# Expert-tile tail: one more unrolled turn, and a new schedule of scatters and sends on the Pool queue paced by tile progress

A Trainium2 kernel in raw Bass, reviewed for correctness before it was run.

## The reference

~~~python
import numpy as np
import jax
import jax.numpy as jnp
def _softmax(x, axis=-1):
    return jax.nn.softmax(x, axis=axis)
def _gelu(x):
    return jax.nn.gelu(x, approximate=True)
def _silu(x):
    return jax.nn.silu(x)
def _sigmoid(x):
    return jax.nn.sigmoid(x)
def _layernorm(x, axis=-1, eps=1e-05):
    m = jnp.mean(x, axis=axis, keepdims=True)
    v = jnp.var(x, axis=axis, keepdims=True)
    return (x - m) / jnp.sqrt(v + eps)
def _scatter_add(tgt, idx, src, axis=0):
    return tgt.at[idx].add(src)
def _segment_sum(src, seg, n):
    return jax.ops.segment_sum(src, seg, n)
kernel_name = 'mk_adaln_d1_jaxref_r8_ad3f20'
def setup_inputs(seed: int=0):
    np.random.seed(seed)
    _w = jnp.asarray
    def _L0_attn_setup():
        import jax, jax.numpy as jnp
        import numpy as np
        NUM_HEADS = 16
        LN_EPS = 1e-05
        key = jax.random.key(seed)
        ks = jax.random.split(key, 5)
        B, S, E = (4, 128, 128)
        x = jax.random.normal(ks[0], (B, S, E), dtype=jnp.float32)
        Wq = jax.random.normal(ks[1], (E, E), dtype=jnp.float32) * E ** (-0.5)
        Wk = jax.random.normal(ks[2], (E, E), dtype=jnp.float32) * E ** (-0.5)
        Wv = jax.random.normal(ks[3], (E, E), dtype=jnp.float32) * E ** (-0.5)
        Wo = jax.random.normal(ks[4], (E, E), dtype=jnp.float32) * E ** (-0.5)
        gamma = jnp.ones((E,), dtype=jnp.float32)
        beta = jnp.zeros((E,), dtype=jnp.float32)
        return {'x': x, 'Wq': Wq, 'Wk': Wk, 'Wv': Wv, 'Wo': Wo, 'gamma': gamma, 'beta': beta}
    _L0_attn_in = _L0_attn_setup()
    def _L0_ffn_setup():
        import jax, jax.numpy as jnp
        import numpy as np
        E, K = (8, 2)
        key = jax.random.key(seed)
        ks = jax.random.split(key, 5)
        B, S, H, I = (2, 128, 128, 512)
        scale_h = 1.0 / np.sqrt(H)
        scale_i = 1.0 / np.sqrt(I)
        return {'hidden_states': jax.random.normal(ks[0], (B, S, H), jnp.float32), 'conf_w': jax.random.normal(ks[1], (E, H), jnp.float32) * 0.1 * scale_h, 'conf_b': jnp.zeros((E,), jnp.float32), 'gate_w': jax.random.normal(ks[2], (E, I, H), jnp.float32) * scale_h, 'up_w': jax.random.normal(ks[3], (E, I, H), jnp.float32) * scale_h, 'down_w': jax.random.normal(ks[4], (E, H, I), jnp.float32) * scale_i, 'wealth': jnp.ones((E,), jnp.float32)}
    _L0_ffn_in = _L0_ffn_setup()
    _L0_c = _w((lambda *s: np.random.randn(*s).astype(np.float32) * 0.05)(8, 128))
    _L0_wmod = _w((lambda *s: np.random.randn(*s).astype(np.float32) * 0.05)(128, 6 * 128) * 128 ** (-0.5))
    _d = {'L0_attn_x': _L0_attn_in['x'], 'L0_attn_Wq': _L0_attn_in['Wq'], 'L0_attn_Wk': _L0_attn_in['Wk'], 'L0_attn_Wv': _L0_attn_in['Wv'], 'L0_attn_Wo': _L0_attn_in['Wo'], 'L0_attn_gamma': _L0_attn_in['gamma'], 'L0_attn_beta': _L0_attn_in['beta'], 'L0_ffn_conf_w': _L0_ffn_in['conf_w'], 'L0_ffn_conf_b': _L0_ffn_in['conf_b'], 'L0_ffn_gate_w': _L0_ffn_in['gate_w'], 'L0_ffn_up_w': _L0_ffn_in['up_w'], 'L0_ffn_down_w': _L0_ffn_in['down_w'], 'L0_ffn_wealth': _L0_ffn_in['wealth'], 'L0_c': _L0_c, 'L0_wmod': _L0_wmod}
    _x0 = _d['L0_attn_x']
    _d['L0_attn_x'] = jax.random.normal(jax.random.fold_in(jax.random.key(seed), 1), (8, 512, 128), dtype=_x0.dtype)
    del _x0
    return _d
def reference(L0_attn_x, L0_attn_Wq, L0_attn_Wk, L0_attn_Wv, L0_attn_Wo, L0_attn_gamma, L0_attn_beta, L0_ffn_conf_w, L0_ffn_conf_b, L0_ffn_gate_w, L0_ffn_up_w, L0_ffn_down_w, L0_ffn_wealth, L0_c, L0_wmod):
    def _L0_attn_ref(x, Wq, Wk, Wv, Wo, gamma, beta):
        import jax, jax.numpy as jnp
        import numpy as np
        NUM_HEADS = 16
        LN_EPS = 1e-05
        B, S, E = x.shape
        H = NUM_HEADS
        D = E // H
        scale = 1.0 / D ** 0.5
        q = x @ Wq.T
        k = x @ Wk.T * scale
        v = x @ Wv.T
        qh = q.reshape(B, S, H, D)
        kh = k.reshape(B, S, H, D)
        qk = jnp.einsum('bthd,bshd->bhts', qh, kh)
        causal = jnp.tril(jnp.ones((S, S), dtype=bool))
        qk = jnp.where(causal, qk, -jnp.inf)
        attn = jax.nn.softmax(qk, axis=-1)
        vh = v.reshape(B, S, D, H)
        qkv = jnp.einsum('bsdh,bhts->bthd', vh, attn)
        qkv = qkv.reshape(B, S, E)
        mu = jnp.mean(qkv, axis=-1, keepdims=True)
        var = jnp.mean(jnp.square(qkv - mu), axis=-1, keepdims=True)
        ln = (qkv - mu) * jax.lax.rsqrt(var + LN_EPS) * gamma + beta
        return ln @ Wo.T
    def _L0_ffn_ref(hidden_states, conf_w, conf_b, gate_w, up_w, down_w, wealth):
        import jax, jax.numpy as jnp
        import numpy as np
        E, K = (8, 2)
        x = hidden_states
        confidences = jax.nn.sigmoid(jnp.einsum('bsh,eh->bse', x, conf_w) + conf_b)
        bids = confidences * wealth
        top_bids, selected_experts = jax.lax.top_k(bids, K)
        sorted_bids = -jnp.sort(-bids, axis=-1)
        payments = jnp.broadcast_to(sorted_bids[..., K:K + 1], top_bids.shape)
        routing_weights = jax.nn.softmax(top_bids, axis=-1)
        combine = jnp.sum(jax.nn.one_hot(selected_experts, E, dtype=x.dtype) * routing_weights[..., None], axis=2)
        def ffn(gw, uw, dw):
            g = jnp.einsum('bsh,ih->bsi', x, gw)
            u = jnp.einsum('bsh,ih->bsi', x, uw)
            return jnp.einsum('bsi,hi->bsh', jax.nn.silu(g) * u, dw)
        expert_out = jax.vmap(ffn)(gate_w, up_w, down_w)
        output = jnp.einsum('ebsh,bse->bsh', expert_out, combine)
        return output
    x = L0_attn_x
    mod = (_silu(L0_c) @ L0_wmod).reshape(L0_c.shape[0], 6, 1, -1)
    sa, ca, ga, sb, cb, gb = (mod[:, 0], mod[:, 1], mod[:, 2], mod[:, 3], mod[:, 4], mod[:, 5])
    ga = (2 * (ga >= 0) - 1) * jnp.maximum(jnp.abs(ga), 0.25)
    gb = (2 * (gb >= 0) - 1) * jnp.maximum(jnp.abs(gb), 0.25)
    h = _layernorm(x, axis=-1) * (1 + ca) + sa
    x = x + ga * _L0_attn_ref(h, L0_attn_Wq, L0_attn_Wk, L0_attn_Wv, L0_attn_Wo, L0_attn_gamma, L0_attn_beta)
    h = _layernorm(x, axis=-1) * (1 + cb) + sb
    x = x + gb * _L0_ffn_ref(h, L0_ffn_conf_w, L0_ffn_conf_b, L0_ffn_gate_w, L0_ffn_up_w, L0_ffn_down_w, L0_ffn_wealth)
    return x
_drawn_inputs = setup_inputs
def setup_inputs(seed=0):
    import zlib
    import numpy as np
    out = dict(_drawn_inputs(seed))
    spreads = {'L0_attn_gamma': (1.0, 0.2),
     'L0_attn_beta': (0.0, 0.33),
     'L0_ffn_conf_b': (0.0, 0.1),
     'L0_ffn_wealth': (1.0, 0.2)}
    factors = {}
    for name, (base, spread) in spreads.items():
        noise = np.random.default_rng([zlib.crc32(name.encode()), seed]).standard_normal(out[name].shape)
        drawn = base * np.exp(spread * noise) if base else spread * noise
        out[name] = jnp.asarray(drawn.astype(out[name].dtype))
    for name, factor in factors.items():
        out[name] = (out[name] * factor).astype(out[name].dtype)
    return out
~~~

## The kernel before

This version passed the check below.

Parts that the change does not touch are left out, as marked.

~~~python
from contextlib import ExitStack
import concourse.bass as bass
from concourse import mybir
ALU = mybir.AluOpType
ACT = mybir.ActivationFunctionType
AX = mybir.AxisListType
F32 = mybir.dt.float32
BF16 = mybir.dt.bfloat16
I32 = mybir.dt.int32
P = 128
B = 8
S = 512
E = 128
H = 16
D = E // H
TB = S // P
G = 4
J = H // G
NT = B * TB
PARTS = 3
MPARTS = 2
KROWS = D * PARTS * PARTS
KALL = MPARTS + KROWS
TRIO = 3
KMASK = KALL + -(-P // TRIO)
SPAN = 50
FAINT = -24
PAT = 64
STEPS = B * G
SOFTMAX_SCALE = float(D) ** -0.5
EPS = 1e-5
BIG = -1.0e30
NAT = 11
UNITS = 10
NBANKS, TBANKS = 4, 2
CHUNKS = (0, 1, 3, 2)
NX = 8
FF = 512
FC = FF // P
REGION = B * S + P
ROW = 132
TOK = B * S
FTILES = (2 * TOK) // P + NX - 1
PAIR = 2 * TB
YROWS = 2 * TOK + 2 * NX * P + TB
XROWS = NX * REGION + NX * P
U = 6
TURNS = -(-FTILES // U)
LAST = FTILES - U * (TURNS - 1)
LINKS = 27
HEAD = 5
FULL_B = 5
N1 = U * HEAD
N2 = FTILES - N1
HEAD_ALL = HEAD + 2
N_ALL = U * HEAD_ALL
Y = 2 * U
assert N1 * P <= 2 * S * FULL_B - NX * (P - 1)
C_TOK, C_E0, C_W0, C_W1 = 128, 129, 130, 131
def nat_blocks(k):
    if k < 4:
        return [(0, k, 3, 512)]
    if k < 8:
        return [(0, k - 4, 2, 384)]
    if k < 10:
        return [(0, 2 * (k - 8), 1, 256), (256, 2 * (k - 8) + 1, 1, 256)]
    return [(P * j, j, 0, P) for j in range(J)]
def exp_blocks(u):
    if u < J:
        return [(0, u, 0)]
    if u < 2 * J:
        return [(0, u - J, 1), (384, u - J, 3)]
    return [(0, 2 * (u - 2 * J), 2), (256, 2 * (u - 2 * J) + 1, 2)]
def probs_block(sb):
    return {0: (0, 512, J), 1: (512 * J, 512, 2 * J), 3: (512 * J + 384, 512, 2 * J), 2: (1024 * J, 256, UNITS)}[sb]
def freed_by(unit, units, banks):
    return banks if unit >= banks else units - max(u for u in range(units) if u % banks == unit) + unit
def adaln_attention_moe(nc, x, cT, wmod, wqT, wkT, wvT, woT, gamma, beta,
                        confT, conf_b, wealth, gateT, upT, downT, out):
    qd = nc.dram_tensor("q_parts_dram", [B * H, PARTS, D, S], BF16, kind="Internal").ap()
    kd = nc.dram_tensor("k_parts_dram", [B * H, D, PARTS, S], BF16, kind="Internal").ap()
    xd = nc.dram_tensor("dispatched", [XROWS, ROW], F32, kind="Internal").ap()
    yd = nc.dram_tensor("expert_out", [YROWS, E], F32, kind="Internal").ap()
    with ExitStack() as ctx:
        def sb(name, shape, dt=F32):
            return ctx.enter_context(nc.sbuf_tensor(name, shape, dt))
        sems = {}
        def sem(name):
            sems[name] = ctx.enter_context(nc.semaphore(name))
            return sems[name]
        psN = ctx.enter_context(nc.psum_tensor("psN", [P, NBANKS, 512], F32))
        psT = ctx.enter_context(nc.psum_tensor("psT", [P, TBANKS, 512], F32))
        psO = ctx.enter_context(nc.psum_tensor("psO", [P, 512], F32))
        psM = ctx.enter_context(nc.psum_tensor("psM", [P, 512], F32))
        xall = sb("xall", [P, B, TB, E])
        qst_all = sb("qst_all", [P, G, J, S], BF16)
        kst_all = sb("kst_all", [P, G, J, S], BF16)
        qst = [qst_all[:, g] for g in range(G)]
        kst = [kst_all[:, g] for g in range(G)]
        probs = sb("probs", [P, 2, UNITS * 512])
        vaug = sb("vaug", [P, TB, H, 32])
        vtmp = sb("vtmp", [P, TB, H, D])
        qparts = sb("qparts", [P, PARTS, S], BF16)
        kparts = sb("kparts", [P, PARTS, S], BF16)
        qres = sb("qres", [P, S])
        kres = sb("kres", [P, S])
        hT = sb("hT", [P, S])
        xn = sb("xn", [P, TB, E])
        oT = sb("oT", [P, S])
        on = sb("on", [P, TB, E])
        onn = sb("onn", [P, TB, E])
        lnT = sb("lnT", [P, S])
        proj = sb("proj", [P, TB, E])
        rec = sb("rec", [P, TB, J])
        negm = sb("negm", [P, 2, J, TB])
        mparts = sb("mparts", [P, MPARTS, J, TB], BF16)
        mrow = sb("mrow", [MPARTS * J * TB, P], BF16)
        st = sb("st", [P, TB, 6])
        mv = sb("mv", [P, B, TB, 2])
        vare = sb("vare", [P, B, TB])
        rstd = sb("rstd", [P, B, TB])
        shiftX = sb("shiftX", [P, B, TB])
        stO = sb("stO", [P, TB, 6])
        mvO = sb("mvO", [P, TB, 2])
        vareO = sb("vareO", [P, TB])
        rstdO = sb("rstdO", [P, TB])
        shift2, shiftO = (sb(n, [P, TB]) for n in ("shift2", "shiftO"))
        neghalf = sb("neghalf", [P, B, TB])
        identf = sb("identf", [P, P])
        identb = sb("identb", [P, P], BF16)
# ... lines 131 to 166 left out
        en = sb("en", [P, TB, NX])
        bids, masked_b, t2, t3, first, second, both = (
            sb(n, [P, TB, NX]) for n in ("bids", "masked_b", "t2", "t3", "first", "second", "both"))
        taken = sb("taken", [P, TB + 1, NX])
        tok = sb("tok", [P, NT])
# ... lines 172 to 206 left out
        xg_in = [sem(f"xg_in{i}") for i in range(U)]
        xgT_full, xgT_ready, ew_ready, g_full, u_full, sg_ready, hh_ready = (
            sem("xgT_full"), sem("xgT_ready"), sem("ew_ready"), sem("g_full"), sem("u_full"), sem("sg_ready"),
            sem("hh_ready"))
        y_full, dsc_chain, y_ready = sem("y_full"), sem("dsc_chain"), sem("y_ready")
        y_out = [sem(f"y_out{i}") for i in range(Y)]
        yp_in = [sem(f"yp_in{i}") for i in range(B)]
# ... lines 214 to 232 left out
        nat_full, nat_done = sem("nat_full"), sem("nat_done")
        m_chain, m_parts, mT_full, m_row = sem("m_chain"), sem("m_parts"), sem("mT_full"), sem("m_row")
        m_in = [sem(f"m_in{g}") for g in range(G)]
        t_full, exp_done = sem("t_full"), sem("exp_done")
        pv_done, oT_ready, og_full, og_rec, og_done = (
            sem("pv_done"), sem("oT_ready"), sem("og_full"), sem("og_rec"), sem("og_done"))
        so_chain, rso_chain, rso_ready, onn_ready = sem("so_chain"), sem("rso_chain"), sem("rso_ready"), sem("onn_ready")
        lnT_full, lnT_ready, wo_full, proj_ready, x1_ready = (
            sem("lnT_full"), sem("lnT_ready"), sem("wo_full"), sem("proj_ready"), sem("x1_ready"))
        out_done = sem("out_done")
        banks = [psN[:, i] for i in range(NBANKS)] + [psT[:, i] for i in range(TBANKS)]
        psG, psU, psX = banks[0:2], banks[2:4], banks[5][:, 0:P]
        psY = psO[:, 0:E]
        psF = banks[0:4]
        abs8, clamp8, sign8 = (probs[0:B, 1, i * 4 * E:(i + 1) * 4 * E].rearrange("p (i e) -> p i e", i=4)
                               for i in range(3))
        wm = probs[:, 0, 0:6 * E]
        rowsel = down_w[0:B, NX - 2:NX].rearrange("p e c f -> p (e c f)").rearrange("p (b t) -> p b t", b=B)
        space_p = [probs[:, 1, :], 0]
        space_w = [probs[:, 0, :], 0]
        space_k = [kst_all[:].rearrange("p g j s -> p (g j s)").bitcast(F32), 0]
        space_x = [xn[:].rearrange("p n e -> p (n e)"), 0]
        space_q = [qst_all[:].rearrange("p g j s -> p (g j s)").bitcast(F32), 0]
        def carve(space, *shape):
            n = 1
            for d in shape:
                n *= d
            v = space[0][:, space[1]:space[1] + n]
            space[1] += n
            if len(shape) == 1:
                return v
            names = "abc"[:len(shape)]
            return v.rearrange("p (" + " ".join(names) + ") -> p " + " ".join(names),
                               **dict(zip(names, shape)))
        sg, hh = ([carve(space_p, FF) for _ in range(2)] for _ in range(2))
        ew = [carve(space_w, 2, FF) for _ in range(2)]
        xgT = [carve(space_p, P) for _ in range(2)]
        passed_by, tile_used, tile_row, tile_e = (carve(space_x, n) for n in (N2 * NX, N2, N2, FTILES))
        over_thr = passed_by[:, 0:NX * NT].rearrange("p (e i) -> p e i", e=NX)
        xg = [carve(space_k, ROW) for _ in range(U)]
        ysb = [carve(space_k, E) for _ in range(Y)]
        padrows = carve(space_q, 2 * NX, ROW)
        rows_last = carve(space_k, TB, ROW)
        def h_bank(b):
            return psT[:, 0] if isinstance(b, int) and b == B - 2 else psM
        def k_bank(b):
            return psT[:, 0] if isinstance(b, int) and b == 0 else psM
        mod_bank = psT[0:B, 1]
        def rows_of(b):
            return rows_last if b == B - 1 else rows[b % 2]
        yp = [probs[:, b // 4, b % 4 * 2 * TB * E:(b % 4 + 1) * 2 * TB * E].rearrange("p (k n e) -> p k n e", k=2, n=TB)
              for b in range(B)]
        def slots_of(b):
            return slots_last if b == B - 1 else slots[b % 2]
        def dispatched_before(eng, b):
            for i in range(2):
                eng.wait_ge(dispatched[i], 16 * 2 * TB * len(range(i, b, 2)))
        passed = {e: sem(f"passed_{e}") for e in ("sp", "pe", "dve", "pool")}
        def hold(name, eng, s, value):
            eng.wait_ge(s, value)
            if not isinstance(value, int):
                eng.sem_inc(passed[name], 1)
        def step_at(b, g, n):
            return b + (g + n) // G, (g + n) % G
        def has_earlier(b):
            return not (isinstance(b, int) and b == 0)
        def there(b, g, n):
            return not isinstance(b, int) or 0 <= G * b + g + n < STEPS
        def has_batch(b):
            return not isinstance(b, int) or 0 <= b < B
        EARLY = 4
        FILL_LOAD, FILL_UNIT, FILL_MAX = 12, 4, 12
        LATER = {0: 4, 1: 5, 2: 6, 4: 7}
        SCATTERS = ((3, 0), (3, 4), (3, 8), (0, 3), (0, 9), (1, 2), (1, 9), (2, 4))
        IN_LAST = sum(g == G - 1 for g, _ in SCATTERS)
        IN_TAIL = (1, 3, 5, 7, 9)
        NEXT_TAIL = (12, 13, 14, 15, 16, 17, 18, 19)
        LAST_TAIL = (19, 20, 21, 21, 22, 23, 24, 25)
        NO_SEND = (13, 15, 17, 19, 21, 23, 25)
        TWO_SENDS = (26, 28, 30, 32, 34, 36, 38)
        def all_steps(step):
            for s in range(STEPS):
                step(s // G, s % G)
        def y_at(i, u):
            if isinstance(i, int) and i < HEAD_ALL:
                return (U * i + u) % Y, (U * i + u) // Y
            return u, i + (len(range(u, N_ALL, Y)) - HEAD_ALL)
        def pairs_in(eng, first):
            for u in range(Y):
                sent = len(range(u, N_ALL, Y))
                if u < U:
                    sent += TURNS - HEAD_ALL - (u >= LAST)
                eng.wait_ge(y_out[u], 16 * sent)
            for b in range(first, B, 2):
                eng.dma_start(yp[b].rearrange("p k n e -> p (k n e)"),
                              yd[b * P * PAIR:(b + 1) * P * PAIR, :].rearrange("(p r) e -> p (r e)", r=PAIR)
                              ).then_inc(yp_in[b], 16)
        block = ctx.enter_context(nc.Block())
        @block.sync
        def _(sp):
            def x_load(b):
                sp.dma_start(xall[:, b], x[b].rearrange("(n p) e -> p n e", p=P)).then_inc(x_in[b], 16)
            def max_zero(g):
                sp.dma_start(qst[g][0:MPARTS].rearrange("p j (n t) -> p (j n) t", t=P),
                             zero_b[0:MPARTS].unsqueeze(1).broadcast_to([MPARTS, J * TB, P])).then_inc(st_in[g], 16)
            sp.dma_start(cs[:], cT).then_inc(c_in, 16)
            x_load(0)
            sp.dma_start(wm, wmod).then_inc(wm_in, 16)
            for dst, src in ((wq, wqT), (wk, wkT), (wv, wvT), (wo, woT)):
                sp.dma_start(dst[:], src).then_inc(w_in, 16)
            sp.dma_start(gam[:], gamma).then_inc(w_in, 16)
            sp.dma_start(bet[:], beta).then_inc(w_in, 16)
            sp.wait_ge(zeroed, 5)
            sp.wait_ge(ones_set, 1)
            sp.dma_start(kst_all[0:MPARTS].rearrange("p g j (n t) -> p (g j n) t", t=P),
                         ones_b[:].unsqueeze(1).broadcast_to([MPARTS, H * TB, P])).then_inc(ones_in, 16)
            for g in range(G):
                max_zero(g)
            x_load(1)
            sp.dma_start(conf_w[:], confT).then_inc(fc_in, 16)
            sp.dma_start(confb[:], conf_b).then_inc(fc_in, 16)
            sp.dma_start(wealth_bc[:], wealth.broadcast_to([P, NX])).then_inc(fc_in, 16)
            for b in range(2, 4):
                x_load(b)
            def q_out(b, i, ready):
                sp.wait_ge(ready, b + 1)
                sp.dma_start(qd[b * H:(b + 1) * H, i], qparts[:, i, :]).then_inc(qk_out, 16)
            def k_out(b, i, ready):
                sp.wait_ge(ready, b + 1)
                sp.dma_start(kd[b * H:(b + 1) * H, :, i].rearrange("h d t -> (h d) t"), kparts[:, i, :]).then_inc(qk_out, 16)
            def stacks_in(b, g):
                max_zero(g)
                parts_in(b, g)
            def parts_in(b, g):
                heads = slice(b * H + g * J, b * H + (g + 1) * J)
                q_rows = qd[heads].rearrange("j a d t -> (a d) j t")
                k_rows = kd[heads].rearrange("j d b t -> (d b) j t")
                for i in range(PARTS):
                    sp.dma_start(qst[g][MPARTS + i:KALL:PARTS], q_rows).then_inc(st_in[g], 16)
                    sp.dma_start(kst[g][MPARTS + i * D * PARTS:MPARTS + (i + 1) * D * PARTS], k_rows).then_inc(st_in[g], 16)
            def max_rows(b, g):
                hold("sp", sp, m_row, 4 * b + g + 1)
                for a in range(MPARTS):
                    sp.dma_start(qst[g][a:a + 1].rearrange("p j (n t) -> p (j n) t", t=P),
                                 mrow[a * J * TB:(a + 1) * J * TB, :]).then_inc(m_in[g], 16)
            def step(b, g):
                if there(b, g, -1) and there(b, g, 3):
                    if g == 1:
                        hold("sp", sp, qk_out, 96 * (b + 2))
                    hold("sp", sp, t_full, UNITS * (4 * b + g))
                    stacks_in(*step_at(b, g, 3))
                if there(b, g, 1):
                    max_rows(*step_at(b, g, 1))
                if g == 0 and has_batch(b + 1):
                    for i in range(PARTS):
# ... lines 388 to 428 left out
            for j in range(N1):
                tile_in(*divmod(j, U))
                if N1 - 7 <= j < N1 - 3:
                    pads_out_of(2 * (j - N1 + 7))
# ... lines 433 to 436 left out
            for j in range(N1, N_ALL):
                tile_in(*divmod(j, U))
            with sp.Fori(HEAD_ALL, TURNS - 1) as i:
                for u in range(U):
                    tile_in(i, u)
# ... lines 442 to 449 left out
        def _(pe):
# ... lines 451 to 546 left out
            def experts(b):
                if h_bank(b) is psM:
                    take((z_ready, b + 1))
                else:
                    pe.wait_ge(h2T_ready, b + 1)
                pe.matmul(h_bank(b)[:, 0:TB * NX], onesrow[:], confb[:].unsqueeze(1).broadcast_to([1, TB, NX]),
# ... lines 553 to 557 left out
            def rank(b):
                if h_bank(b) is psM:
                    take((r_chain, LINKS * b + 21))
                else:
                    pe.wait_ge(z_ready, b + 1)
                pe.wait_ge(taken_chain, 5 * b + 6)
# ... lines 564 to 823 left out
            L = B - 1
# ... lines 825 to 852 left out
            def gate_up(i, u):
                j, par = U * i + u, u % 2
                pe.wait_ge(xgT_ready, j + 1)
                if isinstance(i, int) and j == 0:
                    pe.wait_ge(ew_first, 1)
                else:
                    pe.wait_ge(ew_ready, j)
                if not (isinstance(i, int) and j < 2):
                    pe.wait_ge(hh_ready, j - 1)
                for half, bank, full in ((0, psG, g_full), (1, psU, u_full)):
                    for c in range(FC):
                        mm = pe.matmul(bank[par][:, c * P:(c + 1) * P], ew[par][:, half, c * P:(c + 1) * P], xgT[par],
                                       start=True, stop=True)
                    mm.then_inc(full, 1)
            def down(i, u):
# ... lines 868 to 870 left out
                if not (isinstance(i, int) and j == 0):
                    pe.wait_ge(y_ready, j)
                for c in range(FC):
                    mm = pe.matmul(psY, hh[par][:, c * P:(c + 1) * P], down_w[:, bass.ds(e, 1), c, :],
                                   start=(c == 0), stop=(c == FC - 1))
                mm.then_inc(y_full, 1)
            def at(i, u):
                return i + u // U, u % U
            def turn(i, last=False):
                for u in range(LAST if last else U):
                    if not (last and u == LAST - 1):
                        turn_in(*at(i, u + 1))
# ... lines 883 to 887 left out
            for j in range(N1):
                turn_in(*divmod(j + 1, U))
                gate_up(*divmod(j, U))
                between(j)
                if j > 0:
                    down(*divmod(j - 1, U))
            pe.wait_ge(tiles_ready, 2)
            for i in range(HEAD, HEAD_ALL):
                turn(i)
            with pe.Fori(HEAD_ALL, TURNS - 1) as i:
                turn(i)
            turn(TURNS - 1, last=True)
            down(TURNS - 1, LAST - 1)
        @block.scalar
        def _(act):
# ... lines 903 to 952 left out
            def place_v(b):
                act.wait_ge(v_tmp, b + 1)
                if isinstance(b, int) and b == 0:
                    act.wait_ge(vaug_set, 2)
                else:
                    act.wait_ge(pv_done, 16 * b)
                nc.scalar.activation(vaug[:, :, :, 0:D], vtmp[:], ACT.Copy).then_inc(v_ready, 1)
            def keep_max(b, g):
                act.wait_ge(mT_full, 4 * b + g + 1)
                s = 4 * b + g
                if not (isinstance(b, int) and s == 0):
                    pb, pg = (b, g - 1) if g else (b - 1, G - 1)
                    act.wait_ge(m_in[pg], 16 * MPARTS * (pb + 1))
                nc.scalar.activation(mrow[:], psM[:].bitcast(BF16)[0:MPARTS * J * TB, 0:P], ACT.Copy).then_inc(m_row, 1)
# ... lines 967 to 989 left out
            def keep_z(b):
                act.wait_ge(z_full, b + 1)
                if has_earlier(b):
                    act.wait_ge(r_chain, LINKS * (b - 1) + 1 if isinstance(b, int) else LINKS * b)
                nc.scalar.activation(en[:].rearrange("p n e -> p (n e)"), h_bank(b)[:, 0:TB * NX], ACT.Exp, scale=-1.0
                                     ).then_inc(z_ready, 1)
# ... lines 996 to 1127 left out
            L = B - 1
# ... lines 1129 to 1145 left out
            def keep_weights(i, u):
                j, par = U * i + u, u % 2
                e = act.value_load(tile_w_i[0:1, bass.ds(j, 1)], min_val=0, max_val=NX - 1)
                if not (isinstance(i, int) and j < 2):
                    act.wait_ge(u_full, j - 1)
                nc.scalar.activation(ew[par][:].rearrange("p k f -> p (k f)"),
                                     gu_w[:, bass.ds(e, 1)].rearrange("p o k f -> p (o k f)"), ACT.Copy).then_inc(ew_ready, 1)
            def silu(i, u):
                j, par = U * i + u, u % 2
                act.wait_ge(g_full, j + 1)
                if not (isinstance(i, int) and j < 2):
                    act.wait_ge(hh_ready, j - 1)
                nc.scalar.activation(sg[par], psG[par], ACT.Silu).then_inc(sg_ready, 1)
            def at(i, u):
                return i + u // U, u % U
            def turn(i, last=False):
                for u in range(LAST if last else U):
                    if not (last and u == LAST - 1):
                        keep_weights(*at(i, u + 1))
# ... lines 1165 to 1168 left out
            for j in range(N1):
                if j == N1 - 1:
                    act.wait_ge(tiles_ready, 2)
                keep_weights(*divmod(j + 1, U))
                silu(*divmod(j, U))
                between(j)
            for i in range(HEAD, HEAD_ALL):
                turn(i)
            with act.Fori(HEAD_ALL, TURNS - 1) as i:
                turn(i)
            turn(TURNS - 1, last=True)
# ... lines 1180 to 1187 left out
        def _(dve):
            V = nc.vector
# ... lines 1190 to 1271 left out
            def over(ap, shape):
                return ap.unsqueeze(2).broadcast_to(shape)
            grid = [P, TB, NX]
            def route(b, i):
                def done(n):
                    hold("dve", dve, r_chain, LINKS * b + n)
                def last(ins):
                    ins.then_inc(r_chain, 1)
                slot = h_bank(b)[:, 0:TB * NX].rearrange("p (n e) -> p n e", n=TB)
                if i == 0:
                    hold("dve", dve, z_ready, b + 1)
# ... lines 1283 to 1286 left out
                if i == 2:
                    done(2)
                    last(V.tensor_tensor(bids[:], t3[:], wealth_bc[:].unsqueeze(1).broadcast_to(grid), ALU.mult))
                for at, src, pick, best, rk in ((3, bids, first, best1, rank1), (9, masked_b, second, best2, rank2)):
                    if i == at:
                        done(at)
# ... lines 1293 to 1305 left out
                if i == 8:
                    done(8)
                    last(V.scalar_tensor_tensor(out=masked_b[:], in0=first[:], scalar=BIG, in1=bids[:],
                                                op0=ALU.mult, op1=ALU.add))
                if i == 14:
                    done(14)
                    last(V.tensor_tensor(both[:], first[:], second[:], ALU.add))
                if i == 15:
                    done(15)
# ... lines 1315 to 1323 left out
                if i == 19:
                    hold("dve", dve, slot_full, b + 1)
                    last(V.tensor_tensor(t2[:], first[:], slot, ALU.mult))
                if i == 20:
                    last(V.tensor_tensor(t3[:], second[:], slot, ALU.mult))
                if i == 21:
                    done(19)
# ... lines 1331 to 1556 left out
            def head_shares():
# ... lines 1558 to 1560 left out
                link(V.tensor_tensor(own, own, nfull[:], ALU.min))
            def table(js, n, first):
                w = js.stop - js.start
                wide = [P, w, NX]
# ... lines 1565 to 1569 left out
                link(V.tensor_reduce(used, v, axis=AX.X, op=ALU.add))
                if first is None:
                    link(V.tensor_tensor(used, jv[:, 0:w], used, ALU.subtract))
                else:
                    link(V.scalar_tensor_tensor(out=used, in0=jv[:, 0:w], scalar=first, in1=used, op0=ALU.add,
                                                op1=ALU.subtract))
                link(V.tensor_scalar(row, tile_e[:, js], float(REGION), None, ALU.mult))
# ... lines 1577 to 1634 left out
            L = B - 1
# ... lines 1636 to 1687 left out
            def keep_tile(i, u):
                j, par = U * i + u, u % 2
                dve.wait_ge(xgT_full, j + 1)
                if not (isinstance(i, int) and j < 2):
                    dve.wait_ge(u_full, j - 1)
                V.tensor_copy(xgT[par], psX).then_inc(xgT_ready, 1)
            def multiply(i, u):
                j, par = U * i + u, u % 2
                dve.wait_ge(sg_ready, j + 1)
                dve.wait_ge(u_full, j + 1)
                if not (isinstance(i, int) and j < 2):
                    dve.wait_ge(y_full, j - 1)
# ... lines 1700 to 1717 left out
            def weigh(i, u):
                j = U * i + u
                dve.wait_ge(y_full, j + 1)
                dve.wait_ge(dsc_chain, 5 * j + 5)
                V.tensor_scalar(ysb[y_at(i, u)[0]], psY, dsc[u][:, 3:4], None, ALU.mult).then_inc(y_ready, 1)
            def at(i, u):
                return i + u // U, u % U
            def turn(i, last=False):
                for u in range(LAST if last else U):
                    if not (last and u == LAST - 1):
                        keep_tile(*at(i, u + 1))
# ... lines 1729 to 1732 left out
            for j in range(N1):
                keep_tile(*divmod(j + 1, U))
                ahead(j)
                multiply(*divmod(j, U))
                behind(j)
                if j > 0:
                    weigh(*divmod(j - 1, U))
                weights(*divmod(j, U))
            for i in range(HEAD, HEAD_ALL):
                turn(i)
            with dve.Fori(HEAD_ALL, TURNS - 1) as i:
                turn(i)
            turn(TURNS - 1, last=True)
# ... lines 1746 to 1754 left out
        def _(pool):
# ... lines 1756 to 1767 left out
            def pattern(t, fills, done):
                off = KALL - PAT
                for i, fill in enumerate(fills):
                    gp.affine_select(out=t[PAT:P], in_=t[PAT:P], compare_op=ALU.not_equal, fill=fill, base=TRIO * off - i,
                                     pattern=[[1, P]], channel_multiplier=-TRIO).then_inc(pat_chain, 1)
# ... lines 1773 to 1778 left out
            def inv_std(m2, ve, rs, chain, ready):
                gp.tensor_scalar(ve, m2, EPS, None, ALU.add).then_inc(chain[0], 1)
                hold("pool", pool, *chain)
                n = neghalf[:, 0] if len(ve.shape) == 2 else neghalf[:, 0:ve.shape[1]]
                gp.tensor_tensor(rs, ve, n, ALU.pow).then_inc(ready, 1)
            def x_inv(batches, n):
# ... lines 1785 to 1817 left out
            def count(b):
# ... lines 1819 to 1825 left out
                for n in range(TB):
                    hold("pool", pool, taken_chain, 5 * b + 2 + n)
                    gp.tensor_tensor(taken[:, n + 1], taken[:, n], both[:, n], ALU.add).then_inc(taken_chain, 1)
            def scatter(b, i):
                n, k = divmod(i, 2)
                hold("pool", pool, r_chain, LINKS * (b + 1))
                gp.indirect_dma_start(xd[:, :], bass.IndirectOffsetOnAxis(ap=slots_of(b)[:, k, n:n + 1], axis=0),
                                      rows_of(b)[:, n, :], None).then_inc(dispatched[b % 2], 16)
            def scatter_at(b, g, unit):
                i = SCATTERS.index((g, unit))
                sent = b - 2 if g == 3 else b - 3
                if has_batch(sent):
                    if unit:
                        pool.wait_ge(exp_done, UNITS * (4 * b + g) + unit)
                    scatter(sent, i)
            def step(b, g):
                if g == 0:
                    if has_batch(b - 2):
                        h_scale(b - 2)
                    if has_batch(b + 1) and has_earlier(b):
                        low(b + 1, qres, qparts, q_mid, q_parts)
                    if has_batch(b - 2):
                        h_shift(b - 2)
                    scatter_at(b, g, 3)
                    if has_batch(b + 1):
                        low(b + 1, kres, kparts, k_mid, k_parts)
                    scatter_at(b, g, 9)
                elif g == 1:
                    scatter_at(b, g, 2)
                    if has_batch(b - 1):
                        o_inv(b - 1)
                    if has_batch(b - 2):
                        count(b - 2)
                    if b == 0:
                        x_inv(slice(2, B), 3)
                        x_shift(slice(2, B))
                    scatter_at(b, g, 9)
                elif g == 2:
                    scatter_at(b, g, 4)
                    if has_batch(b - 1):
                        add_attn(b - 1)
                elif g == 3:
                    scatter_at(b, g, 0)
                    scatter_at(b, g, 4)
                    if has_batch(b - 1):
                        h_inv(b - 1)
                    scatter_at(b, g, 8)
            x_inv(slice(0, 1), 1)
            pool.wait_ge(rs_ready, 1)
            gp.memset(kpat[PAT:P], -2.0 ** (FAINT + 2 * SPAN)).then_inc(pat_chain, 1)
            pool.wait_ge(pat_chain, 5)
            gp.affine_select(out=kpat[PAT:P], in_=kpat[PAT:P], compare_op=ALU.is_ge, fill=0.0, base=TRIO * (KALL - PAT) - TRIO,
                             pattern=[[1, P]], channel_multiplier=-TRIO).then_inc(pat_chain, 1)
            pool.wait_ge(pat_chain, 6)
            pattern(kpat, (-2.0 ** (FAINT - SPAN), -2.0 ** FAINT, -2.0 ** (FAINT + SPAN)), 6)
            gp.nop().then_inc(pat_ready, 1)
            gp.affine_select(out=rowsel, in_=rowsel, compare_op=ALU.not_equal, fill=1.0, base=0,
                             pattern=[[-1, B], [0, P]], channel_multiplier=1).then_inc(mod8_ready, 1)
            gp.memset(onesrow[:], 1.0).then_inc(f_const, 1)
            gp.memset(ones[:], 1.0).then_inc(f_zero, 1)
            pool.wait_ge(f_zero, 1)
            gp.affine_select(out=before_t[:], in_=ones[:], compare_op=ALU.is_ge, fill=0.0, base=-1,
                             pattern=[[1, P]], channel_multiplier=-1).then_inc(f_const, 1)
            low(0, qres, qparts, q_mid, q_parts)
            low(0, kres, kparts, k_mid, k_parts)
            gp.memset(vaug[:], 0.0).then_inc(vaug_set, 1)
            hold("pool", pool, vaug_set, 1)
            gp.memset(vaug[:, :, :, D:D + 1], 1.0).then_inc(vaug_set, 1)
            gp.iota(pri_i[:], pattern=[[-1, NX]], base=NX, channel_multiplier=0)
            gp.iota(base_i[:], pattern=[[REGION, NX]], base=0, channel_multiplier=0)
            gp.iota(thr_i[:], pattern=[[P, NT]], base=0, channel_multiplier=0)
            gp.iota(jv_i[:], pattern=[[1, FTILES]], base=0, channel_multiplier=0)
            gp.iota(part_i[:], pattern=[[0, 1]], base=0, channel_multiplier=1)
            gp.iota(tok_i[:].rearrange("p (b n) -> p b n", n=TB), pattern=[[P * PAIR, B], [1, TB]], base=0,
                    channel_multiplier=PAIR)
            gp.iota(padtok[:], pattern=[[P, 2 * NX]], base=2 * TOK, channel_multiplier=1).then_inc(f_const, 1)
            x_inv(slice(1, 2), 2)
            low(1, qres, qparts, q_mid, q_parts)
            all_steps(step)
            L = B - 1
            h_scale(L - 1)
            o_inv(L)
            h_shift(L - 1)
            def ahead(j):
                if j == 5:
                    h_inv(L)
                if j == 6:
                    h_scale(L)
                    h_shift(L)
                if j == 8:
                    count(L - 1)
                if j == 13:
                    count(L)
                for b, slots_taken, first in ((L - 2, IN_TAIL, IN_LAST), (L - 1, NEXT_TAIL, 0), (L, LAST_TAIL, 0)):
                    for i, slot in enumerate(slots_taken):
                        if slot == j:
                            scatter(b, first + i)
            def send(i, u):
                hold("pool", pool, y_ready, U * i + u + 1)
                r, _ = y_at(i, u)
                gp.indirect_dma_start(yd[:, :], bass.IndirectOffsetOnAxis(ap=dest[r][:, 0:1], axis=0),
                                      ysb[r], None).then_inc(y_out[r], 16)
            tiles_sent = 0
            for j in range(N_ALL):
                ahead(j)
                for _ in range(0 if j in NO_SEND else 2 if j in TWO_SENDS else 1):
                    send(*divmod(tiles_sent, U))
                    tiles_sent += 1
            with pool.Fori(HEAD_ALL, TURNS - 1) as i:
                for u in range(U):
                    send(i, u)
            for u in range(LAST):
                send(TURNS - 1, u)
            for b in range(B):
                pool.wait_ge(c2_chain, 2 * b + 2)
                gp.tensor_tensor(xall[:, b], xall[:, b], yp[b][:, 0], ALU.add).then_inc(fin_ready, 1)
def kernel(**inputs):
    import numpy as np
    import concourse.bacc as bacc
    from concourse import mybir as mb
    from concourse.bass_utils import run_bass_kernel_spmd as run
    a = {n: np.asarray(v) for n, v in inputs.items()}
    arrays = {
        "x": a["L0_attn_x"],
        "cT": a["L0_c"].T,
        "wmod": a["L0_wmod"],
        "wqT": a["L0_attn_Wq"].T,
        "wkT": a["L0_attn_Wk"].T,
        "wvT": a["L0_attn_Wv"].reshape(D, H, E).transpose(2, 1, 0).reshape(E, E),
        "woT": a["L0_attn_Wo"].T,
        "gamma": a["L0_attn_gamma"].reshape(E, 1),
        "beta": a["L0_attn_beta"].reshape(E, 1),
        "confT": a["L0_ffn_conf_w"].T,
        "conf_b": a["L0_ffn_conf_b"].reshape(1, NX),
        "wealth": a["L0_ffn_wealth"].reshape(1, NX),
        "gateT": a["L0_ffn_gate_w"].transpose(2, 0, 1),
        "upT": a["L0_ffn_up_w"].transpose(2, 0, 1),
        "downT": a["L0_ffn_down_w"].reshape(NX, E, FC, P).transpose(3, 0, 2, 1),
    }
    nc = bacc.Bacc("TRN2", target_bir_lowering=False, num_devices=1)
    feed, args = {}, []
    for name, v in arrays.items():
        v = np.ascontiguousarray(v)
        feed["in_" + name] = v
        args.append(nc.dram_tensor("in_" + name, v.shape, mb.dt.from_np(v.dtype), kind="ExternalInput").ap())
    out = nc.dram_tensor("out_0", (B, S, E), mb.dt.float32, kind="ExternalOutput").ap()
    adaln_attention_moe(nc, *args, out)
    r = run(nc, [feed], core_ids=[0])
    return r.results[0]["out_0"]
~~~

## The change

The Pool engine issues two kinds of indirect DMA in the expert phase: scatters of the last batches' routed rows, and sends of finished expert tiles. The change spreads them over named places in each tile, gated by `g_full`, `u_full` and `y_ready`, so that each DMA is issued at a known point of the pipeline. Wherever no scatter is due, one pending tile is sent if it lags behind. `HEAD_ALL` grows by one turn, so the backlog of sends is worked off in unrolled code before the dynamic loop starts.

~~~diff
--- before.py
+++ after.py
@@ -51,9 +51,9 @@
 HEAD = 5
 FULL_B = 5
 N1 = U * HEAD
 N2 = FTILES - N1
-HEAD_ALL = HEAD + 2
+HEAD_ALL = HEAD + 3
 N_ALL = U * HEAD_ALL
 Y = 2 * U
 assert N1 * P <= 2 * S * FULL_B - NX * (P - 1)
 C_TOK, C_E0, C_W0, C_W1 = 128, 129, 130, 131
@@ -304,13 +304,11 @@
         FILL_LOAD, FILL_UNIT, FILL_MAX = 12, 4, 12
         LATER = {0: 4, 1: 5, 2: 6, 4: 7}
         SCATTERS = ((3, 0), (3, 4), (3, 8), (0, 3), (0, 9), (1, 2), (1, 9), (2, 4))
         IN_LAST = sum(g == G - 1 for g, _ in SCATTERS)
-        IN_TAIL = (1, 3, 5, 7, 9)
-        NEXT_TAIL = (12, 13, 14, 15, 16, 17, 18, 19)
-        LAST_TAIL = (19, 20, 21, 21, 22, 23, 24, 25)
-        NO_SEND = (13, 15, 17, 19, 21, 23, 25)
-        TWO_SENDS = (26, 28, 30, 32, 34, 36, 38)
+        IN_TAIL = ((0, 1), (2, 1), (4, 1), (6, 1), (8, 1))
+        NEXT_TAIL = ((12, 0), (13, 0), (14, 0), (14, 1), (15, 0), (16, 0), (17, 0), (18, 0))
+        LAST_TAIL = ((18, 1), (19, 0), (20, 1), (21, 0), (22, 0), (23, 0), (24, 0), (24, 1))
         def all_steps(step):
             for s in range(STEPS):
                 step(s // G, s % G)
         def y_at(i, u):
@@ -1915,23 +1913,35 @@
                 if j == 8:
                     count(L - 1)
                 if j == 13:
                     count(L)
-                for b, slots_taken, first in ((L - 2, IN_TAIL, IN_LAST), (L - 1, NEXT_TAIL, 0), (L, LAST_TAIL, 0)):
-                    for i, slot in enumerate(slots_taken):
-                        if slot == j:
-                            scatter(b, first + i)
+            def scatter_or_send(j, place, tiles_sent):
+                for b, places, first in ((L - 2, IN_TAIL, IN_LAST), (L - 1, NEXT_TAIL, 0), (L, LAST_TAIL, 0)):
+                    if (j, place) in places:
+                        scatter(b, first + places.index((j, place)))
+                        return tiles_sent
+                if tiles_sent < j:
+                    send(*divmod(tiles_sent, U))
+                    return tiles_sent + 1
+                return tiles_sent
             def send(i, u):
                 hold("pool", pool, y_ready, U * i + u + 1)
                 r, _ = y_at(i, u)
                 gp.indirect_dma_start(yd[:, :], bass.IndirectOffsetOnAxis(ap=dest[r][:, 0:1], axis=0),
                                       ysb[r], None).then_inc(y_out[r], 16)
             tiles_sent = 0
             for j in range(N_ALL):
                 ahead(j)
-                for _ in range(0 if j in NO_SEND else 2 if j in TWO_SENDS else 1):
-                    send(*divmod(tiles_sent, U))
-                    tiles_sent += 1
+                if j % 2 == 1:
+                    pool.wait_ge(g_full, j + 1)
+                    tiles_sent = scatter_or_send(j, 0, tiles_sent)
+                else:
+                    if j > 0:
+                        pool.wait_ge(y_ready, j)
+                        tiles_sent = scatter_or_send(j, 0, tiles_sent)
+                    pool.wait_ge(u_full, j + 1)
+                    tiles_sent = scatter_or_send(j, 1, tiles_sent)
+            send(*divmod(tiles_sent, U))
             with pool.Fori(HEAD_ALL, TURNS - 1) as i:
                 for u in range(U):
                     send(i, u)
             for u in range(LAST):
~~~

## The check

The check is the build for the chip, then a run in the instruction-level simulator with its race detector on. The run must end, and the outputs must be finite and agree with the reference within bounds. The ways it can end:

A. it passes
B. a data race: two accesses to the same memory (SBUF, PSUM or DRAM) that nothing orders, a PSUM bank conflict among them
C. a semaphore race: a wait that different increments can meet, or an increment or clear that is not ordered with a wait and can change what the wait sees
D. deadlock or hang: instructions wait on each other for ever, whether the build finds the cycle, the simulator stops, or the run times out
E. NaN or inf turns up in an output or on the way
F. wrong values: finite, but they differ from the reference by more than the check allows
G. a read of memory that was never written or still holds another tile's data, or an access out of bounds
H. the build refuses the kernel: no space, an operand or instruction that the hardware rules do not allow, or a check of the builder such as low-precision accumulation
I. the chip stops the program with an error

## The review, before the run

Constants: `FTILES` = 71, `U` = 6, `TURNS` = 12, `LAST` = 5, `N1` = 30, `Y` = 12. `HEAD_ALL` goes from 7 to 8 and `N_ALL` from 42 to 48.

**Least trusted: `ysb` slots where unrolled turns meet the Fori.** `y_at` gives slot `(U * i + u) % Y` only when `i` is a Python int below `HEAD_ALL`. Otherwise it gives slot `u`.

DVE's `weigh` lags one tile. The head loop ends by weighing tile 28, and no code stands between it and `turn(HEAD)`. So `turn` must weigh the previous tile, and at u = 0 that is `at(i, -1)` = (i - 1, 5). The body of `turn` is left out, but the visible loops and PE's trailing `down(TURNS - 1, LAST - 1)` leave no other reading.

On the first Fori trip, `i - 1` is a register expression, so `y_at` returns slot 5.
- Before: that tile was 41, and 41 % 12 = 5. The two rules agreed.
- After: that tile is 47, and 47 % 12 = 11. They disagree.

Pool sends tile 47 statically through `send(*divmod(tiles_sent, U))`, i.e. `send(7, 5)`, with `ysb[11]` and `dest[11]`. DVE puts tile 47's result in `ysb[5]`.

Two consequences follow.
- `ysb[5]` was last sent for tile 41. `weigh` waits only for `y_full` and `dsc_chain`. The slot wait must be in `weights`, and `weights(7, 5)` is static, so it guards slot 11 (tile 35's send). DVE next waits for `y_out[5]` at tile 53. Nothing therefore orders DVE's write of `ysb[5]` after the DMA that reads it for tile 41. The Trainium skill's "DMA: Bandwidth & Descriptors" says only the full completion count shows that a transfer is done. Even if the Pool queue were FIFO, the newest send DVE has waited for is tile 35's.
- The send of tile 47 reads `ysb[11]`, which still holds tile 35's rows, so 128 rows of `yd` would be wrong at the end. The unordered write comes earlier in the run than the output comparison.

**Send and scatter counts: safe.**
- The scatters are 5 + 8 + 8 = 21. Every named place exists, since odd j has only place 0. `IN_LAST` = 3, so indices 3 to 7 finish batch L-2.
- `tiles_sent` reaches 11 after j = 11, 12 after j = 12, 13 after j = 16, 15 after j = 24, 24 after j = 30, 42 after j = 42, and 47 after j = 47. The final static send is tile 47 and the Fori resumes at 48.

**Deadlock: none found.**
- `y_ready >= j` needs `weights(j - 1)`, hence the send of tile j - 13. The tightest place is j = 24, which needs tile 11; it was issued at j = 12, and 15 tiles are out by then.
- `g_full` and `u_full >= j + 1` need earlier DVE work, `ew_ready` from ACT, `xg_in` from SP's loads and, through `between` and the scatters, earlier Pool work.
- The last scatter is at (24, 1), before tile 30 needs all dispatched rows.
- `ahead(5)`, `ahead(6)`, `ahead(8)` and `ahead(13)` run behind waits no stricter than the old per-tile sends.

**Semaphore totals: safe.**
- With `N_ALL` = 48 each of the 12 slots has 4 static sends. For `i` = 8, `y_at` returns count 4, which matches.
- `pairs_in` expects 4 + 4 for u below 5, 4 + 3 for u = 5, and 4 for u of 6 and up. Pool delivers exactly these. The slot mismatch leaves these counts alone, so it does not hang.
- `g_full` and `u_full` are raised only by PE, and `y_ready` only by DVE. Extra Pool waiters do not alter them.

**Scatter buffers: safe.** The scatters keep batch order 5, 6, 7 and still wait for `r_chain` at `LINKS * (b + 1)`. Batch 7 has `rows_last` and `slots_last`.

**Build, shapes and numerics: safe.** No operand shape, dtype or bank changes. `send` is defined before `scatter_or_send` is first called. `ysb[11]` has been written before, so there is no uninitialised read.

Chances: A 4%, B 82%, C 1%, D 3%, E 0.5%, F 8%, G 0.5%, H 0.5%, I 0.5%.

Forecast: B.

## The result

The version failed with a data race.

~~~text
RaceCondition: Single-core race (core 0)
WRITE(kst_all) without proper synchronization with prior op READ(kst_all) that updates y_out5 to 64, but this WRITE only waited on y_out5 >= 48. The prior op is SDMA packets on SWDGE queue 0 (qPoolDynamic) engines 0,1,2,3,4,5,6,7,8,9,10,11,12,13,14,15 (#105 on engine 0).
Prior Instruction I-15421 :  PL DMACopy out=[dt.float32@expert_out_set:[[128, 10244], [1, 128]]] in=[dt.float32@kst_all_set+1432:[[4096, 128], [1, 128]], dt.int32@dest5_set:[[1, 128], [1, 1]], R[Pool_last_index_15419]] queue=qPoolDynamic mode=Copy oob_is_err=True cce_op=AluOpType.bypass single_packet=False ant_dge_precooked=False  update:S[y_out5]+=16
Current Instruction I-14195 : DVE TensorScalarPtr wait:S[dsc_chain]>=R[DVE_tmp_14192] out=[dt.float32@kst_all_set+1432:[[4096, 128], [1, 128]]] in=[dt.float32@psO_set:[[512, 128], [1, 128]], dt.float32@dsc5_set+3:[[4, 128], [1, 1]]] op0=AluOpType.mult reverse0=False op1=AluOpType.bypass reverse1=False apply_transpose=False is_tensor_scalar_addr=False is_scalar_tensor_tensor=False is_tensor_tensor_scan=False negate_second_output=False  update:S[y_ready]++1
~~~

## The repair

A later version passed the same check. Against the failing version:

~~~diff
--- before.py
+++ after.py
@@ -46,19 +46,19 @@
 XROWS = NX * REGION + NX * P
 U = 6
 TURNS = -(-FTILES // U)
 LAST = FTILES - U * (TURNS - 1)
 LINKS = 27
 HEAD = 5
 FULL_B = 5
 N1 = U * HEAD
 N2 = FTILES - N1
-HEAD_ALL = HEAD + 3
+HEAD_ALL = HEAD + 4
 N_ALL = U * HEAD_ALL
 Y = 2 * U
 assert N1 * P <= 2 * S * FULL_B - NX * (P - 1)
 C_TOK, C_E0, C_W0, C_W1 = 128, 129, 130, 131
 def nat_blocks(k):
     if k < 4:
         return [(0, k, 3, 512)]
     if k < 8:
         return [(0, k - 4, 2, 384)]
~~~

## Why

**The buffer.** `ysb` is carved from `space_k` after the `U` = 6 row buffers of `ROW` = 132 words. So `ysb[r]` starts at word 792 + 128r, and the tool's `kst_all_set+1432` is `ysb[5]`. DVE fills a `ysb` slot in `weigh`; a Pool send reads it and raises `y_out[r]`.

**Two slot rules.** `y_at` returns `(U * i + u) % Y` only when `i` is a Python integer below `HEAD_ALL`. Otherwise it returns `u`. DVE's `weigh` runs one tile behind, so the last unrolled tile is weighed at the start of the first `Fori` trip, as `weigh(i - 1, 5)` with a register `i`. The body of `turn` is left out. The message supports this reading, because the write waits on `dsc_chain>=R[DVE_tmp_14192]`, a register value.

**Arithmetic.**
- With `HEAD_ALL` = 7 the last unrolled tile is 41, and 41 % 12 = 5. The loop rule also gives 5.
- With `HEAD_ALL = HEAD+3` = 8 the last unrolled tile is 47, and 47 % 12 = 11. The loop rule gives 5.

**Order of events.**
1. Slot 5 is sent in unrolled code for tiles 5, 17, 29 and 41, which takes `y_out5` to 16, 32, 48 and 64. The prior read, "updates y_out5 to 64", is therefore tile 41's send. Pool issues it at the second place of j = 42.
2. Before weighing tile 41, DVE had to know that tile 29's send was done. That is the 48 in the message.
3. Tile 47's static bookkeeping uses slot 11, so it waits on `y_out[11]`.
4. In the first `Fori` trip DVE writes tile 47's result into `ysb[5]`, having waited for `y_out5` only up to 48. The wait for 64 belongs to tile 53, later in the same trip, so only the first trip fits the message.

The line holding the slot wait is left out (it should be in `weights`), but 48 and 64 agree with the count `y_at` returns, times 16.

**A second effect.** Pool sends tile 47 through static `send(7, 5)`, from `ysb[11]`. DVE last wrote that slot for tile 35. Tile 47's own product is never sent. This follows from the code; no run printed here shows it.

**The repair.** The only line that acts is `HEAD_ALL = HEAD + 4` = 9. The last unrolled tile becomes 53, and 53 % 12 = 5, so both rules name slot 5 again. Tile 53's static bookkeeping now returns (5, 4), so DVE waits for 64 on `y_out5` before the `Fori` writes the slot, and Pool sends tile 53 from the slot DVE filled. Slot totals follow from `N_ALL` = 54: five sends for slots 0 to 5 and four for slots 6 to 11. For `i` = 9, `y_at` returns count 9 + (5 - 9) = 5, which matches. This cures the race and the wrong slot; it does not merely quiet the check.

It leaves the two rules in place, however: for the last unrolled tile they agree only when `HEAD_ALL` is odd. An assertion such as `(U * HEAD_ALL - 1) % Y == U - 1` would state that (not run).

**Not involved.** The tables `IN_TAIL`, `NEXT_TAIL` and `LAST_TAIL`, `scatter_or_send`, and the pacing by `g_full`, `u_full` and `y_ready` all stay in the version that passed.

**Not settled.** Whether the new schedule would pass with `HEAD_ALL` = 7 is not run. How the outputs of the failing version would differ from the reference is not run either.

## On a chip

Yes. By the code, tile 47's rows would be sent from `ysb[11]`, which holds tile 35's results, whatever the timing; the overwrite of `ysb[5]` does harm only if tile 41's send has not yet finished reading, and the skill page on DMA says only the full completion count shows that a transfer has landed. Neither was run on a chip.

## The review in hindsight

The review forecast B and named the right buffer, tiles and engines. The deciding step was evaluating `y_at` for the one tile that is handled on both sides of the boundary: "Before: that tile was 41, and 41 % 12 = 5. The two rules agreed. After: that tile is 47, and 47 % 12 = 11. They disagree."

It had to infer the call in `turn`, whose body is left out, from the head loop ending at tile 28 and PE's trailing `down`. The register in the tool's `dsc_chain` wait bears that out. It also saw that the static wait guarded slot 11 and that DVE "next waits for `y_out[5]` at tile 53", which is the gap between 48 and 64 in the message.

It separated the race from the stale `ysb[11]` contents and ranked the race first because the write comes before the output comparison. Its count of sends and scatters holds on a recount, and the repaired version keeps the same tables and pacing and passed. One slip leaves the verdict unchanged: j = 24 is not the tightest place for a deadlock. By the same rule j = 24 needs 12 tiles sent with 15 out, while j = 26 needs 14 with 16 out.

## What to carry to other kernels

When a loop's unrolled head changes length, evaluate every slot-index function at the seam, for each engine that runs a tile behind: a tile may be indexed by the static rule on one engine and by the loop rule on another. Check that both give the same slot and that the wait taken belongs to the slot actually written. Matching semaphore totals do not show this, since here every `y_out` total came out right while the slot was wrong.
